# A change to a kernel

A Trainium2 kernel in raw Bass. Each change is traced through the code before it is run; then its result is given, and at the end why.

## The inputs

From the reference program:

~~~python
kernel_name = 'mk_gnn_resnorm_d1_gnn_r8_8d9e11'
_drawn_inputs = setup_inputs
def setup_inputs(seed: int=0):
    np.random.seed(seed)
    _w = jnp.asarray
    def _rec_inputs():
        import jax
        import jax.numpy as jnp
        _gk = jax.random.key(seed)
        x = -0.000202 + 1 * jax.random.normal(jax.random.fold_in(_gk, 1), (6250, 256), jnp.float32)
        src = jax.random.randint(jax.random.fold_in(_gk, 2), (200000,), 0, 6250, jnp.int32)
        dst = jax.random.randint(jax.random.fold_in(_gk, 3), (200000,), 0, 6250, jnp.int32)
        _o = jnp.argsort(dst, stable=True)
        src = src[_o]
        dst = dst[_o]
        return (x, src, dst)
    x, src, dst = _rec_inputs()
    def _L0_gnn_setup():
        import jax, jax.numpy as jnp
        import numpy as np
        N_NODES = 3125
        N_EDGES = 50000
        D = 256
        key = jax.random.key(seed)
        k1, k2, k3, k4, k5 = jax.random.split(key, 5)
        feat = jax.random.normal(k1, (N_NODES, D), dtype=jnp.float32)
        src = jax.random.randint(k2, (N_EDGES,), 0, N_NODES, dtype=jnp.int32)
        dst = jax.random.randint(k3, (N_EDGES,), 0, N_NODES, dtype=jnp.int32)
        a = float(np.sqrt(6.0 / (D + D)))
        W1 = jax.random.uniform(k4, (D, D), minval=-a, maxval=a, dtype=jnp.float32)
        W2 = jax.random.uniform(k5, (D, D), minval=-a, maxval=a, dtype=jnp.float32)
        b = jnp.zeros((D,), dtype=jnp.float32)
        return {'feat': feat, 'W1': W1, 'W2': W2, 'b': b, 'src': src, 'dst': dst}
    _L0_gnn_all = _L0_gnn_setup()
    _L0_gnn_in = {k: v for k, v in _L0_gnn_all.items() if k in ('W1', 'W2', 'b')}
    del _L0_gnn_all
    return {'x': x, 'src': src, 'dst': dst, 'L0_gnn_W1': _L0_gnn_in['W1'], 'L0_gnn_W2': _L0_gnn_in['W2'], 'L0_gnn_b': _L0_gnn_in['b']}
def setup_inputs(seed=0):
    import zlib
    import numpy as np
    out = dict(_drawn_inputs(seed))
    spreads = {'L0_gnn_b': (0.0, 0.8)}
    factors = {'L0_gnn_W2': 5.306}
    for name, (base, spread) in spreads.items():
        noise = np.random.default_rng([zlib.crc32(name.encode()), seed]).standard_normal(out[name].shape)
        drawn = base * np.exp(spread * noise) if base else spread * noise
        out[name] = jnp.asarray(drawn.astype(out[name].dtype))
    for name, factor in factors.items():
        out[name] = (out[name] * factor).astype(out[name].dtype)
    return out
~~~

## The kernel

This version passes the check below. Parts that the changes do not touch are left out, as marked.

~~~python
from contextlib import ExitStack
import concourse.bass as bass
from concourse import mybir
F32 = mybir.dt.float32
F32R = mybir.dt.float32r
BF16 = mybir.dt.bfloat16
I32 = mybir.dt.int32
F16 = mybir.dt.float16
ALU = mybir.AluOpType
ACT = mybir.ActivationFunctionType
AX_X = mybir.AxisListType.X
P = 128
TILES = 8
UNIT = 1
RING = 12
QUARTERS = 4
W = 48
NEAR = 3
LAG = 2
GATHER_BLOCKS = 16
FIRST_SLOT = 14
SLOTS_A_GROUP = (127, 20)
LIST_N = 2
LISTS_W = 5
LIST_STEP = 32
PAD_ID = 8191
PARTS = 3
HALVES = 2
X_CHUNKS = ((0, 2), (2, 8), (8, 14), (14, 20), (20, 26), (26, 32), (32, 38), (38, 44), (44, 49))
STAGE = 3
HT = 16
HI_COLS = 50
HI_RING = 6
G_RING = 3
FIRST_TURNS = 'VVVSVVVSVVS' * 2
LATER_TURNS = 'VGVGVVGVSVGVGVGV'
TABLES_AT = 8
KEYS_AT = 22
TURN_STEP = 2
LAST_SOONER = 2
HOT_WINDOWS = 2
HOT_RING = 3
PAIR_RING = 4
SPAN = 7
BATCH = 4
SLOTS = 8
def build(nc, x, src, dst, w1, w2, bias, src_t, dst_t, starts, spans, out):
    N, D = x.shape
    E = src.shape[0]
    H = D // P
    BLOCKS = -(-N // P)
    BG = GATHER_BLOCKS
    BD = BLOCKS - BG
    ROWS_LAST = N - (BLOCKS - 1) * P
    HIST_GROUPS = -(-E // (P * HT))
    GROUPS = BG * QUARTERS + 1
    TT = HIST_GROUPS * HT
    GT = -(-(GROUPS + 1) // QUARTERS) * QUARTERS * TILES
    WT = LISTS_W
    LISTS_B = P // LIST_N
    WB = -(-LISTS_B // WT)
    HT2 = HOT_WINDOWS * WT
    BATCHES = -(-BD * WB // HOT_WINDOWS)
    SETS = -(-BLOCKS * LISTS_B // P)
    GSETS = BG * LISTS_B // P
    DSETS = SETS - GSETS
    ND0 = BG * P
    LKEYS = LIST_N * BLOCKS
    TAB = DSETS * P
    assert BG * LISTS_B % P == 0 and TAB >= BD * LISTS_B and LKEYS % 2 == 0 and LKEYS <= P
    assert LISTS_W * LKEYS <= 512 and TILES % UNIT == 0
    ROW_CHUNKS = starts.shape[1]
    BELOW_PARTS = ((0, ROW_CHUNKS // 2), (ROW_CHUNKS // 2, ROW_CHUNKS))
    PAIR_PARTS = ((0, 20 * HT), (20 * HT, TT))
    SET_N = P * LIST_N
    assert SET_N & (SET_N - 1) == 0
    assert src_t.shape == (P, TT) and GT * P <= E
    y_dram = nc.dram_tensor("y_parts", [BLOCKS * P, PARTS * D], BF16, kind="Internal").ap()
    ctx = ExitStack()
    with ctx:
        def sb(name, shape, dt):
            return ctx.enter_context(nc.sbuf_tensor(name, shape, dt))
        def sem(name):
            return ctx.enter_context(nc.semaphore(name))
# ... lines 85 to 89 left out
        iota_w = numbers.enter_context(nc.psum_tensor("iota_w", [P, 512], F32))
# ... lines 91 to 96 left out
        rel = sb("rel", [P, GT, 2], F16)
        base_i = sb("base_i", [1, GT // TILES], I32)
        tab = sb("tab", [P, 2, TAB], BF16)
        tab_g = sb("tab_g", [P, GSETS * P], BF16)
        steps_at = sb("steps_at", [P, 2, LIST_N], BF16)
        rs = sb("rs", [P, BLOCKS], F32)
        has = sb("has", [P, BLOCKS], F32)
# ... lines 104 to 124 left out
        def sbt(name, shape, dt):
            return tables.enter_context(nc.sbuf_tensor(name, shape, dt))
# ... lines 127 to 143 left out
        with ph1:
            def sb1(name, shape, dt):
                return ph1.enter_context(nc.sbuf_tensor(name, shape, dt))
# ... lines 147 to 161 left out
            def sbh(name, shape, dt):
                return hist.enter_context(nc.sbuf_tensor(name, shape, dt))
# ... lines 164 to 181 left out
            BX = max(b1 - b0 for b0, b1 in X_CHUNKS)
            stage = sb1("stage", [P, STAGE, BX, PARTS * D], BF16)
            rest = sb1("rest", [P, 2, BX, D], F32)
            def ps1(name, shape):
                return ph1.enter_context(nc.psum_tensor(name, shape, F32))
# ... lines 187 to 198 left out
            CHUNKS = len(X_CHUNKS)
            with nc.Block() as block:
                @block.sync
                def _(sp):
                    sp.dma_start(starts_i[:, :], starts[:, :]).then_inc(s_starts, 16)
                    sp.dma_start(src_i[:, :], src_t[:, :]).then_inc(s_src, 16)
                    sp.dma_start(dst_f[:, :], dst_t[:, 0:GT]).then_inc(s_dst, 16)
                    sp.dma_start(xs[:, 0:BLOCKS - 1, :],
                                 x[0:(BLOCKS - 1) * P, :].rearrange("(c p) d -> p c d", p=P)).then_inc(s_x, 16)
                    sp.wait_ge(s_pad, 1)
                    sp.dma_start(xs[0:ROWS_LAST, BLOCKS - 1, :], x[(BLOCKS - 1) * P:N, :]).then_inc(s_x, 16)
                    sp.dma_start(w1_sb[:, :, :], w1.rearrange("(h p) d -> p h d", p=P)).then_inc(s_w, 16)
                    sp.dma_start(w2_sb[:, :, :], w2.rearrange("(h p) d -> p h d", p=P)).then_inc(s_w, 16)
                    sp.dma_start(bias_sb[:, :], bias.rearrange("(o d) -> o d", o=1).to_broadcast([P, D])
                                 ).then_inc(s_w, 16)
                    for c, (b0, b1) in enumerate(X_CHUNKS):
                        sp.wait_ge(s_p2, c + 1)
                        sp.dma_start(y_dram[b0 * P:b1 * P, :].rearrange("(c p) d -> p c d", p=P),
                                     stage[:, c % STAGE, 0:b1 - b0, :]).then_inc(s_ystore[c % STAGE], 16)
                    sp.wait_ge(s_w, 48)
                @block.gpsimd
                def _(pool):
# ... lines 221 to 260 left out
                    for i, g in enumerate(pooled):
                        pool.wait_ge(s_pairs1, 2 * (sum(g * HT >= t1 for _, t1 in PAIR_PARTS) + 1))
                        if i >= G_RING:
                            pool.wait_ge(s_hist, pooled[i - G_RING] + 1)
# ... lines 265 to 271 left out
                def _(dve):
                    n = [0]
                    def link(ins):
                        n[0] += 1
                        ins.then_inc(s_setup, 1)
                        dve.wait_ge(s_setup, n[0])
# ... lines 278 to 362 left out
                    dve.wait_ge(s_histall, 1)
                    nc.vector.tensor_scalar(deg[:, :], hist_ps[:, 0:BLOCKS], 1.0, None, ALU.max).then_inc(s_deg, 1)
                    dve.wait_ge(s_sqrt, 1)
                    link(nc.vector.reciprocal(rs[:, :], rtmp[:, :]))
# ... lines 367 to 479 left out
                def _(pe):
                    pe.wait_ge(s_iota, 1)
                    for c in range(ROW_CHUNKS):
                        pe.wait_ge(s_below, sum(c >= c1 for _, c1 in BELOW_PARTS) + 1)
                        nc.tensor.matmul(below_ps[:, 0:SETS], starts_below[:, c, :], in_set[:, c, :],
                                         start=(c == 0), stop=False)
# ... lines 486 to 536 left out
        with ph2:
            def sb2(name, shape, dt):
                return ph2.enter_context(nc.sbuf_tensor(name, shape, dt))
            def ps2(name, shape, dt=F32):
                return ph2.enter_context(nc.psum_tensor(name, shape, dt))
            hot = sb2("hot", [P, 2, TILES, W], BF16)
            pairs = sb2("pairs", [P, PAIR_RING, 2, HT2, 2], BF16)
            lo_hot = sb2("lo_hot", [P, HOT_RING, HT2, P], BF16)
            key_hot = sb2("key_hot", [P, HOT_RING, HT2, LKEYS], BF16)
            masks = sb2("masks", [P, 2, 2, LISTS_B, LIST_N], BF16)
            tally = sb2("tally", [P, 3], F32)
            edges = sb2("edges", [P, 1], F32)
# ... lines 549 to 555 left out
            ss = sb2("ss", [P, 2], F32)
            nrm = sb2("nrm", [P, 2], F32)
            inv = sb2("inv", [P, 2], F32)
            stats = sb2("stats", [P, 2, 6], F32)
            mv = sb2("mv", [P, 2, 2], F32)
            veps = sb2("veps", [P, 2], F32)
            std = sb2("std", [P, 2], F32)
            rstd = sb2("rstd", [P, 2], F32)
            counts = sb2("counts", [P, 2, BLOCKS, P], F32R)
            y_rows = sb2("y_rows", [P, RING, UNIT, PARTS * D], BF16)
            gT = sb2("gT", [P, 2 * H, NEAR * P + W], F32)
            grp_ps = ps2("grp_ps", [P, 512])
            win_ps = ps2("win_ps", [P, 2, 512])
            g_ps = ps2("g_ps", [P, 2, 512])
            uvT_ps = ps2("uvT_ps", [P, 512])
            emb_ps = ps2("emb_ps", [P, 512])
            s_zero = sem("s_zero")
            s_rows = [sem(f"s_rows{q}") for q in range(RING)]
            s_hot = sem("s_hot")
            s_used = sem("s_used")
            s_acc = sem("s_acc")
            s_pairs = sem("s_pairs")
            s_lo = sem("s_lo")
            s_win = sem("s_win")
            s_cnt = sem("s_cnt")
            s_dense = sem("s_dense")
            s_lowsum = sem("s_lowsum"); s_whole = sem("s_whole")
            s_gb = sem("s_gb")
            s_near = sem("s_near")
            s_g0 = sem("s_g0")
            s_uv = sem("s_uv"); s_uvT = sem("s_uvT"); s_uvc = sem("s_uvc"); s_prod = sem("s_prod")
            s_emb = sem("s_emb"); s_sq = sem("s_sq"); s_norm = sem("s_norm"); s_v = sem("s_v")
            s_var = sem("s_var"); s_std = sem("s_std"); s_o = sem("s_o")
            s_mask = sem("s_mask"); s_tally = sem("s_tally"); s_flag = sem("s_flag")
            s_xb = [sem("s_xb0"), sem("s_xb1")]
            s_out = [sem("s_out0"), sem("s_out1")]
            GAT = 192
            CW = H * W
            UNITS = TILES // UNIT
            SPLIT = [BLOCKS * i // WB for i in range(WB + 1)]
            DENSE = 1
            WINDOWS = BD * WB
            def lists_of(u):
                c, i = divmod(min(u, WINDOWS), WB)
                return c * LISTS_B + i * WT
            def batch_lists(Q):
                return lists_of(Q * HOT_WINDOWS), lists_of((Q + 1) * HOT_WINDOWS)
            PRODUCTS = (BD + 1) * WB
            PIECES = 26
            ALL = PRODUCTS + PIECES
            ACC_AFTER = 3
            SUMS_AFTER = 4
            EMBED_AFTER = 9
            slots = [FIRST_SLOT + g * SLOTS_A_GROUP[0] // SLOTS_A_GROUP[1] for g in range(GROUPS)]
            slots = [slot + slot % HOT_WINDOWS for slot in slots]
            def group_slot(g):
                return slots[g]
            def last_group(j):
                return min(j * QUARTERS, GROUPS) - 1
            def gathered_from(b):
                at = group_slot(last_group(b + LAG)) + ACC_AFTER
                return at + (WB // 2 - at) % WB
            for b in range(BG):
                at = gathered_from(b)
                for g in range(GROUPS):
                    if at <= slots[g] < at + SUMS_AFTER + 2:
                        slots[g] = at + SUMS_AFTER + 2 + at % HOT_WINDOWS
                    if g >= 1:
                        slots[g] = max(slots[g], slots[g - 1] + 2 * HOT_WINDOWS)
            assert all(b > a for a, b in zip(slots, slots[1:]))
            gathered_at = [gathered_from(b) for b in range(BG)]
            assert not any(at <= slot < at + SUMS_AFTER + 2 for at in gathered_at for slot in slots)
            assert not any(slot % HOT_WINDOWS for slot in slots)
            group_at = {group_slot(g): g for g in range(GROUPS)}
            hot_at = {(group_slot(g - 1) + 1 if g else 0): g for g in range(GROUPS)}
            acc_at = {group_slot(g) + ACC_AFTER: g for g in range(GROUPS)}
            ends = sorted([((d + 2) * WB, DENSE, d) for d in range(BD)] + [(gathered_from(b), 0, b) for b in range(BG)])
            assert all(b[0] - a[0] >= WB // 2 for a, b in zip(ends, ends[1:])) and ends[-1][0] + 16 < ALL
            ends[-1] = (ends[-1][0] - LAST_SOONER,) + ends[-1][1:]
            end_at = {at: n for n, (at, _, _) in enumerate(ends)}
            end_of = {(k, b): n for n, (_, k, b) in enumerate(ends)}
            def ends_due(u, after):
                return [end_at[u - after]] if u - after in end_at else []
            def node_block(n):
                _, k, b = ends[n]
                return b + BG if k == DENSE else b
            couples = sorted((end_of[k, b], k, tuple(range(b, min(b + 2, count))))
                             for k, count in ((0, BG), (DENSE, BD)) for b in range(0, count, 2))
            assert all(at >= i for i, (at, _, _) in enumerate(couples))
            TALLY = len(couples)
            FLAG = TALLY + 1
            def rows_in(n):
                return ROWS_LAST if node_block(n) == BLOCKS - 1 else P
            with nc.Block() as block:
                @block.sync
                def _(sp):
                    def load(n):
                        at, m = node_block(n) * P, rows_in(n)
                        sp.dma_start(xb[0:m, n % 2, :], x[at:at + m, :]).then_inc(s_xb[n % 2], 16)
                    load(0)
                    load(1)
                    for n in range(len(ends)):
                        at, m = node_block(n) * P, rows_in(n)
                        sp.wait_ge(s_o, n + 1)
                        sp.dma_start(out[at:at + m, :], emb[0:m, n % 2, :]).then_inc(s_out[n % 2], 16)
                        if n + 2 < len(ends):
                            load(n + 2)
                    for k in range(2):
                        sp.wait_ge(s_out[k], 16 * len(range(k, len(ends), 2)))
                @block.gpsimd
                def _(pool):
                    def gathers(k):
                        if k >= RING:
                            pool.wait_ge(s_used, k - RING + 1)
                            nc.gpsimd.nop(nofuse=True)
                        for t in range(UNIT):
                            at = k * UNIT + t
                            nc.gpsimd.indirect_dma_start(
                                out=y_rows[:, k % RING, t, :], out_offset=None, in_=y_dram[:, :],
                                in_offset=bass.IndirectOffsetOnAxis(ap=idx_tab[:, at:at + 1], axis=0)
                            ).then_inc(s_rows[k % RING], 16)
                    nc.gpsimd.memset(gT[:, :, :], 0.0)
                    nc.gpsimd.drain().then_inc(s_zero, 1)
                    for i in range(STAGE):
                        pool.wait_ge(s_ystore[i], 16 * len(range(i, CHUNKS, STAGE)))
                    nc.gpsimd.nop(nofuse=True)
                    for k in range(GROUPS * UNITS):
                        gathers(k)
                @block.scalar
                def _(act):
                    def pair_up(Q):
                        if Q >= PAIR_RING:
                            act.wait_ge(s_lo, Q - PAIR_RING + 1)
                        l0, l1 = batch_lists(Q)
                        nc.scalar.copy(pairs[:, Q % PAIR_RING, :, 0:l1 - l0, :],
                                       tab[:, :, l0:l1].unsqueeze(3).to_broadcast([P, 2, l1 - l0, 2])
                                       ).then_inc(s_pairs, 1)
                    def keep_counts(u):
                        c, i = divmod(u, WB)
                        act.wait_ge(s_win, u + 1)
                        if i == 0 and c == 1:
                            for slot in range(STAGE):
                                act.wait_ge(s_ystore[slot], 16 * len(range(slot, CHUNKS, STAGE)))
                        if i == 0 and c >= 2:
                            act.wait_ge(s_dense, c - 1)
                        l0, l1 = lists_of(u) - c * LISTS_B, lists_of(u + 1) - c * LISTS_B
                        nc.scalar.copy(counts[:, c % 2, :, l0 * LIST_N:l1 * LIST_N],
                                       win_ps[:, u % 2, 0:(l1 - l0) * LKEYS].rearrange("p (d s) -> p s d", s=BLOCKS)
                                       ).then_inc(s_cnt, 1)
                    def block_sums(b):
                        j = b + LAG
                        act.wait_ge(s_near, j)
                        if b >= 1:
                            act.wait_ge(s_g0, b)
                        nc.scalar.copy(gb[:, :, :], gT[:, (j % 2) * H:(j % 2) * H + H, 0:P]).then_inc(s_gb, 1)
                    def low_sums(n):
                        _, _, b = ends[n]
                        at = node_block(n)
                        act.wait_ge(s_dense, b + 1)
                        if n >= 1:
# ... lines 716 to 718 left out
                    def copy_uvT(n):
                        act.wait_ge(s_uvT, n + 1)
                        if n >= 1:
                            act.wait_ge(s_prod, n)
                        nc.scalar.copy(uvT[:, :, :], uvT_ps[:, :].rearrange("p (h n) -> p h n", n=P)
                                       ).then_inc(s_uvc, 1)
                    def row_norm(n):
                        e = n % 2
                        act.wait_ge(s_emb, n + 1)
                        read = sum(ends[end_of[0, b]][0] <= ends[n][0] + EMBED_AFTER for b in range(BG))
                        if read:
                            act.wait_ge(s_g0, read)
                        nc.scalar.activation(squares, emb[:, e, :], ACT.Square, accum_out=ss[:, e:e + 1]
                                             ).then_inc(s_sq, 1)
                        act.wait_ge(s_sq, n + 1)
                        nc.scalar.activation(nrm[:, e:e + 1], ss[:, e:e + 1], ACT.Sqrt).then_inc(s_norm, 1)
                    def row_std(n):
                        e = n % 2
                        act.wait_ge(s_var, n + 1)
                        nc.scalar.activation(std[:, e:e + 1], veps[:, e:e + 1], ACT.Sqrt).then_inc(s_std, 1)
                    for Q in range(PAIR_RING):
                        pair_up(Q)
                    for u in range(ALL):
                        if u % HOT_WINDOWS == 0 and u < WINDOWS:
                            for w in range(u, min(u + HOT_WINDOWS, WINDOWS)):
                                keep_counts(w)
                            if u // HOT_WINDOWS + PAIR_RING < BATCHES:
                                pair_up(u // HOT_WINDOWS + PAIR_RING)
                        for n in ends_due(u, 0):
                            if ends[n][1] != DENSE:
                                block_sums(ends[n][2])
                        for n in ends_due(u, 1):
                            if ends[n][1] == DENSE:
                                low_sums(n)
                        for n in ends_due(u, 6):
                            copy_uvT(n)
                        for n in ends_due(u, EMBED_AFTER):
                            row_norm(n)
                        for n in ends_due(u, EMBED_AFTER + 2):
                            row_std(n)
                @block.tensor
                def _(pe):
                    def group(g):
                        pe.wait_ge(s_hot, g + 1)
                        if g >= 1:
                            pe.wait_ge(s_acc, g)
                        read = [end_of[0, b] for b in range(BG) if gathered_at[b] < slots[g]]
                        if read:
                            pe.wait_ge(s_uv, read[-1] + 1)
                        for q in range(UNITS):
                            k = g * UNITS + q
                            pe.wait_ge(s_rows[k % RING], (k // RING + 1) * (16 * UNIT))
                            for h in range(H):
                                for t in range(UNIT):
                                    for m in range(PARTS):
                                        of = m * D + h * P
                                        last = nc.tensor.matmul(grp_ps[:, h * W:(h + 1) * W],
                                                                y_rows[:, k % RING, t, of:of + P],
                                                                hot[:, g % 2, q * UNIT + t, :],
                                                                start=(q == 0 and h == 0 and t == 0 and m == 0),
                                                                stop=(q == UNITS - 1 and t == UNIT - 1 and m == PARTS - 1),
                                                                skip_group_check=True)
                            last.then_inc(s_used, 1)
                    def window(u):
                        Q = u // HOT_WINDOWS
                        if u % HOT_WINDOWS == 0:
                            pe.wait_ge(s_lo, Q + 1)
                        if u >= 2:
                            pe.wait_ge(s_cnt, u - 1)
                        for t in range(lists_of(u + 1) - lists_of(u)):
                            of = lists_of(u) - batch_lists(Q)[0] + t
                            last = nc.tensor.matmul(win_ps[:, u % 2, t * LKEYS:(t + 1) * LKEYS],
                                                    lo_hot[:, Q % HOT_RING, of, :],
                                                    key_hot[:, Q % HOT_RING, of, :], start=True, stop=True)
                        last.then_inc(s_win, 1)
                    def product(u):
                        c, i = u // WB - 1, u % WB
                        if i == 0:
                            pe.wait_ge(s_cnt, (c + 1) * WB)
                            if c >= 2:
                                pe.wait_ge(s_uv, end_of[DENSE, c - 2] + 1)
                        for s in range(SPLIT[i], SPLIT[i + 1]):
                            last = nc.tensor.matmul(g_ps[:, c % 2, :], counts[:, c % 2, s, :], yp[:, s, :],
                                                    start=(s == 0), stop=(s == BLOCKS - 1))
                        if i == WB - 1:
                            last.then_inc(s_dense, 1)
                    def turn_sums(b):
                        pe.wait_ge(s_gb, b + 1)
                        if b >= 1:
                            pe.wait_ge(s_uv, end_of[0, b - 1] + 1)
                        pe.wait_ge(s_acc, sum(slot <= gathered_at[b] for slot in slots))
                        for h in range(H):
                            last = nc.tensor.transpose(grp_ps[:, GAT + h * P:GAT + (h + 1) * P], gb[:, h, :], ident[:, :])
                        last.then_inc(s_g0, 1)
                    def turn_uv(n):
                        pe.wait_ge(s_uv, n + 1)
                        if n >= 1:
                            pe.wait_ge(s_uvc, n)
                        for i in range(2):
                            for h in range(H):
                                last = nc.tensor.transpose(uvT_ps[:, (i * H + h) * P:(i * H + h + 1) * P],
                                                           uv[:, i, h * P:(h + 1) * P], ident[:, :])
                        last.then_inc(s_uvT, 1)
                    def weights(n):
                        pe.wait_ge(s_uvc, n + 1)
                        if n >= 1:
                            pe.wait_ge(s_emb, n)
                        if n < TALLY:
                            pe.wait_ge(s_mask, n + 1)
                            for j, _ in enumerate(couples[n][2]):
                                for i, sign in enumerate((ones_b, minus_b)):
                                    nc.tensor.matmul(emb_ps[:, D + j:D + j + 1],
                                                     masks[:, j, i, :, :].rearrange("p l k -> p (l k)"), sign[:, :],
                                                     start=(i == 0), stop=(i == 1))
                        if n == FLAG:
                            pe.wait_ge(s_tally, 1)
                            nc.tensor.matmul(emb_ps[0:1, D:D + 1], edges[:, :], ones_f[:, :], start=True, stop=True)
                        for i, w in enumerate((w1_sb, w2_sb)):
                            for h in range(H):
                                last = nc.tensor.matmul(emb_ps[:, 0:D], uvT[:, i * H + h, :], w[:, h, :],
                                                        start=(i == 0 and h == 0), stop=(i == 1 and h == H - 1))
                        last.then_inc(s_prod, 1)
                    for u in range(ALL):
                        if u in group_at:
                            group(group_at[u])
                        if u % HOT_WINDOWS == 0 and u < WINDOWS:
                            for w in range(u, min(u + HOT_WINDOWS, WINDOWS)):
                                window(w)
                        if WB <= u < PRODUCTS:
                            product(u)
                        for n in ends_due(u, 1):
                            if ends[n][1] != DENSE:
                                turn_sums(ends[n][2])
                        for n in ends_due(u, 5):
                            turn_uv(n)
                        for n in ends_due(u, 7):
                            weights(n)
                @block.vector
                def _(dve):
                    def one_hots(g):
                        if g >= 2:
                            dve.wait_ge(s_used, (g - 1) * UNITS)
                        nc.vector.tensor_tensor(
                            hot[:, g % 2, :, :].rearrange("p t (c two) -> p t c two", two=2),
                            iota_ps[:, 0:W].rearrange("p (c two) -> p c two", two=2).unsqueeze(1)
                            .to_broadcast([P, TILES, W // 2, 2]),
                            rel[:, g * TILES:(g + 1) * TILES, :].unsqueeze(2).to_broadcast([P, TILES, W // 2, 2]),
                            ALU.is_equal).then_inc(s_hot, 1)
# ... lines 867 to 879 left out
                    def move_on(j):
                        if j > LAG + 1:
                            dve.wait_ge(s_gb, j - 1 - LAG)
                        dve.wait_ge(s_acc, last_group(j) + 1)
                        keep = (NEAR - 1) * P + W
                        new, old = slice((j % 2) * H, (j % 2) * H + H), slice(((j + 1) % 2) * H, ((j + 1) % 2) * H + H)
                        nc.vector.tensor_copy(gT[:, new, 0:keep], gT[:, old, P:P + keep])
                        nc.vector.memset(gT[:, new, keep:], 0.0).then_inc(s_near, 1)
                    def place_hots(Q, k):
                        dve.wait_ge(s_pairs, Q + 1)
                        cols, hots = ((LKEYS, key_hot), (P, lo_hot))[k]
                        l0, l1 = batch_lists(Q)
                        tiles = l1 - l0
                        last = nc.vector.tensor_tensor(
                            hots[:, Q % HOT_RING, 0:tiles, :].rearrange("p t (c two) -> p t c two", two=2),
                            iota_bps[:, 0:cols].rearrange("p (c two) -> p c two", two=2).unsqueeze(1)
                            .to_broadcast([P, tiles, cols // 2, 2]),
                            pairs[:, Q % PAIR_RING, k, 0:tiles, :].unsqueeze(2).to_broadcast([P, tiles, cols // 2, 2]),
                            ALU.is_equal)
                        if k == 1:
                            last.then_inc(s_lo, 1)
                    links = [0]
                    def link(ins):
                        links[0] += 1
                        ins.then_inc(s_v, 1)
                        dve.wait_ge(s_v, links[0])
                    def sums(n):
                        _, k, b = ends[n]
                        e, at = n % 2, node_block(n)
                        if k == DENSE:
                            dve.wait_ge(s_lowsum, b + 1)
                        else:
                            dve.wait_ge(s_g0, b + 1)
                        dve.wait_ge(s_xb[e], (n // 2 + 1) * 16)
                        if n >= 1:
                            dve.wait_ge(s_uvT, n)
                        if k == DENSE:
                            nc.vector.scalar_tensor_tensor(out=uv[:, 1, :], in0=g_ps[:, b % 2, 0:D],
                                                           scalar=rs[:, at:at + 1], in1=low_sum,
                                                           op0=ALU.mult, op1=ALU.add).then_inc(s_whole, 1)
                            dve.wait_ge(s_whole, b + 1)
                            nc.vector.tensor_tensor(uv[:, 0, :], uv[:, 1, :], xb[:, e, :], ALU.add)
                            nc.vector.tensor_tensor(uv[:, 1, :], uv[:, 1, :], xb[:, e, :], ALU.mult).then_inc(s_uv, 1)
                        else:
                            g_in = grp_ps[:, GAT:GAT + D]
                            nc.vector.scalar_tensor_tensor(out=uv[:, 0, :], in0=g_in, scalar=rs[:, at:at + 1],
                                                           in1=xb[:, e, :], op0=ALU.mult, op1=ALU.add)
                            nc.vector.scalar_tensor_tensor(out=uv[:, 1, :], in0=g_in, scalar=rs[:, at:at + 1],
                                                           in1=xb[:, e, :], op0=ALU.mult, op1=ALU.mult).then_inc(s_uv, 1)
                    def list_masks(n):
                        if n >= 1:
                            dve.wait_ge(s_prod, n)
                        _, k, blocks = couples[n]
                        keys = tab[:, 0, :] if k == DENSE else tab_g
                        for j, b in enumerate(blocks):
                            last = nc.vector.tensor_tensor(
                                masks[:, j, :, :, :],
                                keys[:, b * LISTS_B:(b + 1) * LISTS_B].unsqueeze(1).unsqueeze(3)
                                .to_broadcast([P, 2, LISTS_B, LIST_N]),
                                steps_at[:, :, :].unsqueeze(2).to_broadcast([P, 2, LISTS_B, LIST_N]), ALU.is_ge)
                        last.then_inc(s_mask, 1)
                    def in_degrees(n):
                        if n < TALLY:
# ... lines 943 to 945 left out
                            link(nc.vector.tensor_scalar(has[:, at], emb_ps[:, D:D + len(blocks)], 0.0, None, ALU.is_gt))
                        if n == TALLY:
                            nc.vector.reduce_sum(tally[:, 0:1], degrees[:, :], axis=AX_X)
                            nc.vector.reduce_sum(tally[:, 1:2], degrees[:, BG:], axis=AX_X)
# ... lines 950 to 953 left out
                        if n == FLAG:
                            nc.vector.tensor_scalar(general[0:1, :], emb_ps[0:1, D:D + 1], reached[0:1, 0:1],
                                                    float(2 * E + GROUPS), ALU.add, ALU.not_equal).then_inc(s_flag, 1)
                    def embed(n):
                        e, at = n % 2, node_block(n)
                        dve.wait_ge(s_prod, n + 1)
                        in_degrees(n)
                        if n >= 2:
                            dve.wait_ge(s_out[e], n // 2 * 16)
                        link(nc.vector.scalar_tensor_tensor(out=emb[:, e, :], in0=emb_ps[:, 0:D], scalar=has[:, at:at + 1],
                                                            in1=bias_sb[:, :], op0=ALU.mult, op1=ALU.add))
                        nc.vector.scalar_tensor_tensor(out=emb[:, e, :], in0=emb[:, e, :], scalar=0.01,
                                                       in1=emb[:, e, :], op0=ALU.mult, op1=ALU.max).then_inc(s_emb, 1)
                    def residual(n):
                        e = n % 2
                        dve.wait_ge(s_norm, n + 1)
                        link(nc.vector.tensor_scalar(nrm[:, e:e + 1], nrm[:, e:e + 1], 1e-12, None, ALU.max))
                        link(nc.vector.reciprocal(inv[:, e:e + 1], nrm[:, e:e + 1]))
                        link(nc.vector.scalar_tensor_tensor(out=emb[:, e, :], in0=emb[:, e, :], scalar=inv[:, e:e + 1],
                                                            in1=xb[:, e, :], op0=ALU.mult, op1=ALU.add))
                        link(nc.vector.bn_stats(stats[:, e, :], emb[:, e, :]))
                        nc.vector.nop(nofuse=True)
                        link(nc.vector.bn_aggr(mv[:, e, :], stats[:, e, :]))
                        nc.vector.tensor_scalar(veps[:, e:e + 1], mv[:, e, 1:2], 1e-5, None, ALU.add).then_inc(s_var, 1)
                    def layer_norm(n):
                        e = n % 2
                        dve.wait_ge(s_std, n + 1)
                        link(nc.vector.reciprocal(rstd[:, e:e + 1], std[:, e:e + 1]))
                        nc.vector.tensor_scalar(emb[:, e, :], emb[:, e, :], mv[:, e, 0:1], rstd[:, e:e + 1],
                                                ALU.subtract, ALU.mult).then_inc(s_o, 1)
                    for Q in range(2):
                        place_hots(Q, 0)
                        place_hots(Q, 1)
                    for u in range(ALL):
                        if u < WINDOWS and u // HOT_WINDOWS + 2 < BATCHES:
                            Q, k = u // HOT_WINDOWS + 2, u % HOT_WINDOWS
                            if k == 0 and u >= HOT_WINDOWS:
                                dve.wait_ge(s_win, u)
                            place_hots(Q, k)
                        if u in hot_at:
                            one_hots(hot_at[u])
                        for n in ends_due(u, SUMS_AFTER):
                            sums(n)
                            if n < TALLY:
                                list_masks(n)
                        if u in acc_at:
                            accumulate(acc_at[u])
                            g = acc_at[u] + 1
                            if g % QUARTERS == 0:
                                move_on(g // QUARTERS)
                            if g == GROUPS:
                                move_on(BG + 1)
                        for n in ends_due(u, EMBED_AFTER):
                            embed(n)
                        for n in ends_due(u, EMBED_AFTER + 2):
                            residual(n)
                        for n in ends_due(u, EMBED_AFTER + 5):
                            layer_norm(n)
        numbers.close()
        ph3 = ExitStack()
        with ph3:
            def sb3(name, shape, dt):
                return ph3.enter_context(nc.sbuf_tensor(name, shape, dt))
            def ps3(name, shape):
                return ph3.enter_context(nc.psum_tensor(name, shape, F32))
            PASSES = BLOCKS // SPAN
            NODES = SPAN * P
            LISTS = next(n for n in range(P, 0, -1) if E % n == 0 and E // n % (SLOTS * BATCH) == 0)
            EDGES = E // LISTS
            TURNS = EDGES // (SLOTS * BATCH)
            LINKS3 = 8
            assert PASSES * SPAN == BLOCKS
            p_src = sb3("p_src", [P, EDGES], I32)
            p_dsti = sb3("p_dsti", [P, EDGES], I32)
# ... lines 1028 to 1071 left out
            def rows_of(p, i):
                return ROWS_LAST if isinstance(p, int) and p * SPAN + i == BLOCKS - 1 else P
            def when_general(engine):
                flag = engine.value_load(general[0:1, 0:1], min_val=0, max_val=1)
                return engine.If(flag > 0)
            with nc.Block() as block:
                @block.sync
                def _(sp):
                    with when_general(nc.sync):
                        sp.wait_ge(q_pad, 1)
                        sp.dma_start(p_src[0:LISTS, :], src.rearrange("(q e) -> q e", e=EDGES)).then_inc(q_edges, 16)
                        sp.dma_start(p_dsti[0:LISTS, :], dst.rearrange("(q e) -> q e", e=EDGES)).then_inc(q_edges, 16)
                        sp.wait_ge(q_edges, 32)
                        def stores(p):
                            for i in range(SPAN):
                                at = p * (SPAN * P) + i * P
                                n = rows_of(p, i)
                                sp.dma_start(p_x[0:n, :], x[bass.ds(at, n), :]).then_inc(q_x, 16)
                                sp.wait_ge(q_out, p * SPAN + (i + 1))
                                sp.dma_start(out[bass.ds(at, n), :], p_out[0:n, :]).then_inc(q_done, 16)
                                sp.wait_ge(q_done, (p * SPAN + (i + 1)) * 16)
                                sp.sem_inc(q_stored, 1)
                        sp.sem_inc(q_stored, 1)
                        run_passes(nc.sync, stores)
                @block.gpsimd
                def _(pool):
                    with when_general(nc.gpsimd):
                        nc.gpsimd.memset(p_src[:, :], 0)
                        nc.gpsimd.memset(p_dsti[:, :], PAD_ID)
                        nc.gpsimd.memset(p_x[:, :], 0.0)
                        nc.gpsimd.drain().then_inc(q_pad, 1)
                        nc.gpsimd.iota(p_iotai[:, :], pattern=[[1, NODES]], base=0,
                                       channel_multiplier=0).then_inc(q_iota, 1)
                        def gathers(turn, n, slot, t):
                            pool.wait_ge(q_num, n + 1)
                            nc.gpsimd.nop(nofuse=True)
                            pool.wait_ge(q_batch, n + 1)
                            nc.gpsimd.nop(nofuse=True)
                            for k in range(BATCH):
                                nc.gpsimd.indirect_dma_start(
                                    out=p_rows[:, slot, k, :], out_offset=None, in_=y_dram[:, :],
                                    in_offset=bass.IndirectOffsetOnAxis(ap=p_rownum[:, slot, k:k + 1], axis=0)
                                ).then_inc(q_rows[slot], 16)
                        run_passes(nc.gpsimd, lambda p: run_batches(nc.gpsimd, p, gathers))
                @block.scalar
                def _(act):
                    with when_general(nc.scalar):
                        act.wait_ge(q_edges, 32)
                        def numbers(turn, n, slot, t):
                            act.wait_ge(q_batch, n + 1)
                            nc.scalar.copy(p_rownum[:, slot, :],
                                           p_src[:, bass.ds(t * (SLOTS * BATCH) + slot * BATCH, BATCH)]
                                           ).then_inc(q_num, 1)
                        def ends(p):
                            run_batches(nc.scalar, p, numbers)
                            for i in range(SPAN):
                                n = p * SPAN + i
                                act.wait_ge(q_turned, n + 1)
                                nc.scalar.copy(p_uvT[:, :, :], turn_ps[:, :].rearrange("p (h n) -> p h n", n=P)
                                               ).then_inc(q_uvT, 1)
                                act.wait_ge(q_emb, n + 2)
                                nc.scalar.activation(p_y[:, :], p_emb[:, :], ACT.Square, accum_out=p_ss[:, :]
                                                     ).then_inc(q_sq, 1)
                                act.wait_ge(q_sq, n + 1)
                                nc.scalar.activation(p_norm[:, :], p_ss[:, :], ACT.Sqrt).then_inc(q_norm, 1)
                                act.wait_ge(q_var, n + 1)
                                nc.scalar.activation(p_std[:, :], p_veps[:, :], ACT.Sqrt).then_inc(q_std, 1)
                        run_passes(nc.scalar, ends)
                @block.tensor
                def _(pe):
                    with when_general(nc.tensor):
                        def batch(turn, n, slot, t):
                            pe.wait_ge(q_rows[slot], turn * (16 * BATCH) + 16 * BATCH)
                            pe.wait_ge(q_hot, n + 1)
                            for k in range(BATCH):
# ... lines 1147 to 1182 left out
                def _(dve):
                    with when_general(nc.vector):
                        def one_hots(turn, n, slot, t):
                            dve.wait_ge(q_batch, n + (SLOTS - 1))
                            for k in range(BATCH):
                                last = nc.vector.tensor_scalar(
                                    p_hot[:, slot % 2, k, :], p_iota[:, :],
                                    p_dst[:, bass.ds(t * (SLOTS * BATCH) + (slot * BATCH + k), 1)], None, ALU.is_equal)
                            last.then_inc(q_hot, 1)
                        def link(ins, n, at):
                            ins.then_inc(q_v, 1)
                            dve.wait_ge(q_v, n * LINKS3 + at)
                        def ends(p):
                            run_batches(nc.vector, p, one_hots)
                            dve.wait_ge(q_sums, p + 1)
                            for i in range(SPAN):
# ... lines 1199 to 1210 left out
                                nc.vector.scalar_tensor_tensor(
                                    out=p_emb[:, :], in0=p_emb[:, :], scalar=0.01, in1=p_emb[:, :],
                                    op0=ALU.mult, op1=ALU.max).then_inc(q_emb, 1)
                                dve.wait_ge(q_norm, n + 1)
                                link(nc.vector.tensor_scalar(p_norm[:, :], p_norm[:, :], 1e-12, None, ALU.max), n, 2)
# ... lines 1216 to 1241 left out
_INS = ['x', 'src', 'dst', 'L0_gnn_W1', 'L0_gnn_W2', 'L0_gnn_b']
def kernel(**inputs):
# ... lines 1244 to 1249 left out
    for name in _INS:
        a = _np.ascontiguousarray(inputs[name])
        arrays[f"in_{name}_dram"] = a
        args.append(nc.dram_tensor(f"in_{name}_dram", a.shape, _mybir.dt.from_np(a.dtype), kind="ExternalInput").ap())
    edges = {k: _np.asarray(inputs[k]) for k in ('src', 'dst')}
    E = edges['src'].shape[0]
# ... lines 1256 to 1263 left out
    for name, a in (('src_t', padded['src'].reshape(tiles, P).T),
# ... lines 1265 to 1268 left out
        args.append(nc.dram_tensor(f"in_{name}_dram", a.shape, _mybir.dt.from_np(a.dtype), kind="ExternalInput").ap())
    shape = tuple(inputs['x'].shape)
    args.append(nc.dram_tensor("out_0_dram", shape, _mybir.dt.float32, kind="ExternalOutput").ap())
# ... lines 1272 to 1275 left out
~~~

## The check

Each version is built for the chip and then run in the instruction-level simulator with its race detector on. The run must end, and the outputs must be finite and agree with the reference within bounds. A version can fail by a data race, a semaphore race, a deadlock, NaN or inf, wrong values, a read of memory that it has not written, or a refusal by the build. The simulator fills memory that was never written with NaN and refuses most reads of bytes that still belong to an earlier tile.

## Change 1, to the kernel above

~~~diff
--- before.py
+++ after.py
@@ -11,17 +11,17 @@
 AX_X = mybir.AxisListType.X
 P = 128
 TILES = 8
-UNIT = 1
-RING = 12
+UNIT = 2
+RING = 7
 QUARTERS = 4
 W = 48
 NEAR = 3
 LAG = 2
 GATHER_BLOCKS = 16
-FIRST_SLOT = 14
-SLOTS_A_GROUP = (127, 20)
+FIRST_SLOT = 16
+SLOTS_A_GROUP = (765, 100)
 LIST_N = 2
-LISTS_W = 5
+WINDOW_LISTS = (5, 4, 4) * 4 + (4, 4, 4)
 LIST_STEP = 32
 PAD_ID = 8191
 PARTS = 3
@@ -37,10 +37,10 @@
 TABLES_AT = 8
 KEYS_AT = 22
 TURN_STEP = 2
-LAST_SOONER = 2
-HOT_WINDOWS = 2
-HOT_RING = 3
-PAIR_RING = 4
+LAST_SOONER = 3
+HOT_WINDOWS = 3
+HOT_RING = 2
+PAIR_RING = 3
 SPAN = 7
 BATCH = 4
 SLOTS = 8
@@ -56,11 +56,10 @@
     GROUPS = BG * QUARTERS + 1
     TT = HIST_GROUPS * HT
     GT = -(-(GROUPS + 1) // QUARTERS) * QUARTERS * TILES
-    WT = LISTS_W
-    LISTS_B = P // LIST_N
-    WB = -(-LISTS_B // WT)
-    HT2 = HOT_WINDOWS * WT
-    BATCHES = -(-BD * WB // HOT_WINDOWS)
+    LISTS_B = sum(WINDOW_LISTS)
+    WB = len(WINDOW_LISTS)
+    HT2 = max(sum(WINDOW_LISTS[i:i + HOT_WINDOWS]) for i in range(0, WB, HOT_WINDOWS))
+    BATCHES = BD * WB // HOT_WINDOWS
     SETS = -(-BLOCKS * LISTS_B // P)
     GSETS = BG * LISTS_B // P
     DSETS = SETS - GSETS
@@ -68,7 +67,7 @@
     LKEYS = LIST_N * BLOCKS
     TAB = DSETS * P
     assert BG * LISTS_B % P == 0 and TAB >= BD * LISTS_B and LKEYS % 2 == 0 and LKEYS <= P
-    assert LISTS_W * LKEYS <= 512 and TILES % UNIT == 0
+    assert LISTS_B * LIST_N == P and max(WINDOW_LISTS) * LKEYS <= 512 and WB % HOT_WINDOWS == 0 and TILES % UNIT == 0
     ROW_CHUNKS = starts.shape[1]
     BELOW_PARTS = ((0, ROW_CHUNKS // 2), (ROW_CHUNKS // 2, ROW_CHUNKS))
     PAIR_PARTS = ((0, 20 * HT), (20 * HT, TT))
@@ -565,10 +564,10 @@
             y_rows = sb2("y_rows", [P, RING, UNIT, PARTS * D], BF16)
             gT = sb2("gT", [P, 2 * H, NEAR * P + W], F32)
             grp_ps = ps2("grp_ps", [P, 512])
-            win_ps = ps2("win_ps", [P, 2, 512])
+            win_ps = ps2("win_ps", [P, HOT_WINDOWS, 512])
             g_ps = ps2("g_ps", [P, 2, 512])
             uvT_ps = ps2("uvT_ps", [P, 512])
-            emb_ps = ps2("emb_ps", [P, 512])
+            emb_ps = uvT_ps
             s_zero = sem("s_zero")
             s_rows = [sem(f"s_rows{q}") for q in range(RING)]
             s_hot = sem("s_hot")
@@ -597,7 +596,7 @@
             WINDOWS = BD * WB
             def lists_of(u):
                 c, i = divmod(min(u, WINDOWS), WB)
-                return c * LISTS_B + i * WT
+                return c * LISTS_B + sum(WINDOW_LISTS[:i])
             def batch_lists(Q):
                 return lists_of(Q * HOT_WINDOWS), lists_of((Q + 1) * HOT_WINDOWS)
             PRODUCTS = (BD + 1) * WB
@@ -605,9 +604,9 @@
             ALL = PRODUCTS + PIECES
             ACC_AFTER = 3
             SUMS_AFTER = 4
-            EMBED_AFTER = 9
+            EMBED_AFTER = 10
             slots = [FIRST_SLOT + g * SLOTS_A_GROUP[0] // SLOTS_A_GROUP[1] for g in range(GROUPS)]
-            slots = [slot + slot % HOT_WINDOWS for slot in slots]
+            slots = [slot + -slot % HOT_WINDOWS for slot in slots]
             def group_slot(g):
                 return slots[g]
             def last_group(j):
@@ -619,7 +618,7 @@
                 at = gathered_from(b)
                 for g in range(GROUPS):
                     if at <= slots[g] < at + SUMS_AFTER + 2:
-                        slots[g] = at + SUMS_AFTER + 2 + at % HOT_WINDOWS
+                        slots[g] = at + SUMS_AFTER + 2 + -(at + SUMS_AFTER + 2) % HOT_WINDOWS
                     if g >= 1:
                         slots[g] = max(slots[g], slots[g - 1] + 2 * HOT_WINDOWS)
             assert all(b > a for a, b in zip(slots, slots[1:]))
@@ -700,7 +699,7 @@
                             act.wait_ge(s_dense, c - 1)
                         l0, l1 = lists_of(u) - c * LISTS_B, lists_of(u + 1) - c * LISTS_B
                         nc.scalar.copy(counts[:, c % 2, :, l0 * LIST_N:l1 * LIST_N],
-                                       win_ps[:, u % 2, 0:(l1 - l0) * LKEYS].rearrange("p (d s) -> p s d", s=BLOCKS)
+                                       win_ps[:, u % HOT_WINDOWS, 0:(l1 - l0) * LKEYS].rearrange("p (d s) -> p s d", s=BLOCKS)
                                        ).then_inc(s_cnt, 1)
                     def block_sums(b):
                         j = b + LAG
@@ -754,7 +753,7 @@
                             copy_uvT(n)
                         for n in ends_due(u, EMBED_AFTER):
                             row_norm(n)
-                        for n in ends_due(u, EMBED_AFTER + 2):
+                        for n in ends_due(u, EMBED_AFTER + 3):
                             row_std(n)
                 @block.tensor
                 def _(pe):
@@ -783,11 +782,11 @@
                         Q = u // HOT_WINDOWS
                         if u % HOT_WINDOWS == 0:
                             pe.wait_ge(s_lo, Q + 1)
-                        if u >= 2:
-                            pe.wait_ge(s_cnt, u - 1)
+                        if u >= HOT_WINDOWS:
+                            pe.wait_ge(s_cnt, u - HOT_WINDOWS + 1)
                         for t in range(lists_of(u + 1) - lists_of(u)):
                             of = lists_of(u) - batch_lists(Q)[0] + t
-                            last = nc.tensor.matmul(win_ps[:, u % 2, t * LKEYS:(t + 1) * LKEYS],
+                            last = nc.tensor.matmul(win_ps[:, u % HOT_WINDOWS, t * LKEYS:(t + 1) * LKEYS],
                                                     lo_hot[:, Q % HOT_RING, of, :],
                                                     key_hot[:, Q % HOT_RING, of, :], start=True, stop=True)
                         last.then_inc(s_win, 1)
@@ -813,7 +812,7 @@
                     def turn_uv(n):
                         pe.wait_ge(s_uv, n + 1)
                         if n >= 1:
-                            pe.wait_ge(s_uvc, n)
+                            pe.wait_ge(s_emb, n)
                         for i in range(2):
                             for h in range(H):
                                 last = nc.tensor.transpose(uvT_ps[:, (i * H + h) * P:(i * H + h + 1) * P],
@@ -821,8 +820,6 @@
                         last.then_inc(s_uvT, 1)
                     def weights(n):
                         pe.wait_ge(s_uvc, n + 1)
-                        if n >= 1:
-                            pe.wait_ge(s_emb, n)
                         if n < TALLY:
                             pe.wait_ge(s_mask, n + 1)
                             for j, _ in enumerate(couples[n][2]):
@@ -981,14 +978,14 @@
                         link(nc.vector.reciprocal(rstd[:, e:e + 1], std[:, e:e + 1]))
                         nc.vector.tensor_scalar(emb[:, e, :], emb[:, e, :], mv[:, e, 0:1], rstd[:, e:e + 1],
                                                 ALU.subtract, ALU.mult).then_inc(s_o, 1)
-                    for Q in range(2):
+                    for Q in range(HOT_RING):
                         place_hots(Q, 0)
                         place_hots(Q, 1)
                     for u in range(ALL):
-                        if u < WINDOWS and u // HOT_WINDOWS + 2 < BATCHES:
-                            Q, k = u // HOT_WINDOWS + 2, u % HOT_WINDOWS
-                            if k == 0 and u >= HOT_WINDOWS:
-                                dve.wait_ge(s_win, u)
+                        if u < WINDOWS and u % HOT_WINDOWS < 2 and u // HOT_WINDOWS + HOT_RING < BATCHES:
+                            Q, k = u // HOT_WINDOWS + HOT_RING, u % HOT_WINDOWS
+                            if k == 0:
+                                dve.wait_ge(s_win, u + HOT_WINDOWS)
                             place_hots(Q, k)
                         if u in hot_at:
                             one_hots(hot_at[u])
@@ -1005,9 +1002,9 @@
                                 move_on(BG + 1)
                         for n in ends_due(u, EMBED_AFTER):
                             embed(n)
-                        for n in ends_due(u, EMBED_AFTER + 2):
+                        for n in ends_due(u, EMBED_AFTER + 3):
                             residual(n)
-                        for n in ends_due(u, EMBED_AFTER + 5):
+                        for n in ends_due(u, EMBED_AFTER + 6):
                             layer_norm(n)
         numbers.close()
         ph3 = ExitStack()
~~~

### Trace

1. The diff, hunk by hunk.
 - Constants: `UNIT` 2, `RING` 7, `FIRST_SLOT` 16, `SLOTS_A_GROUP` (765, 100), `WINDOW_LISTS`, `LAST_SOONER` 3, `HOT_WINDOWS` 3, `HOT_RING` 2, `PAIR_RING` 3.
 - Derived shapes: `LISTS_B`, `WB`, `HT2`, `BATCHES`, and one assert.
 - PSUM: `win_ps` gets three banks and `emb_ps` becomes `uvT_ps`.
 - `lists_of`, `EMBED_AFTER` 10, and rounding of `slots` up to multiples of 3.
 - `keep_counts` and `window`: bank index `u % HOT_WINDOWS`, with a new `s_cnt` wait.
 - `turn_uv` waits on `s_emb`; `weights` loses that wait.
 - `row_std`/`residual` move to +3 and `layer_norm` to +6.
 - `place_hots` ring is 2, waiting `s_win` for `u + HOT_WINDOWS`.

2. Shapes. `WINDOW_LISTS` has 12 + 3 = 15 entries and sums to 52 + 12 = 64, so `LISTS_B` = 64 and `WB` = 15. N = 6250 gives `BLOCKS` = 49, `BD` = 33, `WINDOWS` = 495, `BATCHES` = 165, `HT2` = 13. `LKEYS` = 98 and 5·98 = 490 fits 512. Asserts: 64·2 = 128, 15 % 3 = 0, 8 % 2 = 0. All hold.

3. Space. The PSUM allocated through `ps2` before is grp 1 + win 2 + g 2 + uvT 1 + emb 1 = 7; now 1 + 3 + 2 + 1 = 7. SBUF per partition: `y_rows` goes 18432 to 21504, `lo_hot` 7680 to 6656, `key_hot` 5880 to 5096, `pairs` 320 to 312. The net is +1256 bytes. The full total cannot be formed because allocations are left out.

4. Gather ring. `gathers(k)` waits `s_used >= k - 6` for k >= 7. `UNITS` = 4, 65·4 = 260 trips, and `last.then_inc(s_used, 1)` fires once per unit. The two DMAs of a unit add 32 to one semaphore, and the reader waits `(k // RING + 1) * (16 * UNIT)` = 32 at k = 0, 64 at k = 7. Only full totals are awaited, and slot reuse is gated by `s_used`, so partial counts are not mistaken for completion. k = 259 uses slot 0 with total 38·32 = 1216. This closes.

5. Windows. Does `window(u)` overwrite an unread bank? Window 3 waits `s_cnt >= 1`, which is the copy of window 0 from bank 0. Window 494 waits 492, the copy of window 491. Closed by `pe.wait_ge(s_cnt, u - HOT_WINDOWS + 1)`.
 - Hot ring: at u = 0 the Vector engine waits `s_win >= 3` before writing Q = 2 over Q = 0, whose readers are windows 0..2. At u = 486 it waits 489 before Q = 164 overwrites Q = 162.
 - Cycle here? PE at time u needs `s_lo` for Q = u/3, placed initially or at Vector time u − 5, and `s_cnt` up to u, kept at ScalarE time u − 3. No cycle.
 - Pairs: `pair_up(3)` waits `s_lo >= 1`, after both placements of Q = 0. This closes.

6. Alias `emb_ps = uvT_ps`. Transposes fill all 512 columns, then `copy_uvT` reads and raises `s_uvc`. `weights(n)` waits `s_uvc >= n + 1` before overwriting. `embed(n)` reads, then raises `s_emb`, and `turn_uv(n+1)` waits `s_emb >= n + 1`. Products begin with `start=(i == 0 and h == 0)`, so stale written-bits are cleared over the bank, as the Trainium skill's PSUM page describes for `first_mm`. The mask sums finish before that and their data remains. The rest of `in_degrees` is partly left out; the printed reads precede `s_emb` on the Vector queue. The alias adds no ordering gap.

7. Schedule of group slots. Initial slots are 16 + floor(7.65g), rounded up to a multiple of 3. `gathered_from` gives times equal to 7 mod 15. Running the adjustments:
 - b = 0: slot 7 = 69, at = 82; slot 9 = 84 moves to 90.
 - Middle, b = 7: slot 35 = 285, at = 292.
 - b = 12: slot 55 = 438, at = 442; slot 56 moves to 450, 57 to 456, 58 to 462, 59 stays 468.
 - b = 13: at = 472; slot 60 = 477 moves to 480, 61 to 486, 62 = 492, 63 = 498.
 - b = 14: 498 + 3 = 501, 501 % 15 = 6, at = 502. Slot 64 = 507 lies in [502, 508) and moves to 510.
 - b = 15: 513 % 15 = 3, at = 517.
 The slot asserts hold: spacing is at least 6 and each moved slot lands on at + 8.

8. Ends. Dense ends are (d + 2)·15 = 30, ..., 495, 510. The tail sorts as 495 (n = 45), 502 (n = 46), 510 (n = 47), 517 (n = 48). Gaps 7, 8, 7 meet `>= WB // 2` = 7, and 517 + 16 = 533 < `ALL` = 536. Then `LAST_SOONER` = 3 makes the last end 514.

9. Does the earlier final end break the order of `turn_uv`? PE has `turn_uv(47)` at 515, `weights(47)` at 517 and `turn_uv(48)` at 519, waiting `s_emb >= 48` from Vector `embed(47)` at 520. That embed needs `s_prod >= 48` from PE 517 and nothing from PE 519. `copy_uvT(48)` at ScalarE 520 precedes `row_norm(47)`, which `embed(47)` does not need. No cycle from these waits alone.

10. Does the earlier final end break the `xb` load order? `sums(48)` falls at 514 + `SUMS_AFTER` = 518. It executes `dve.wait_ge(s_xb[e], (n // 2 + 1) * 16)` = `s_xb[0] >= 400`, that is 25 loads into slot 0: n = 0, 2, ..., 48. `load(48)` is issued by the sync loop at its n = 46, behind `sp.wait_ge(s_o, n + 1)` = 47. The 47th increment of `s_o` comes from `layer_norm(46)`, the only incrementing function, called at 502 + `EMBED_AFTER + 6` = 518.

11. Order within Vector time u = 518: the loop issues `for n in ends_due(u, SUMS_AFTER): sums(n)` first, and `for n in ends_due(u, EMBED_AFTER + 6): layer_norm(n)` last. So the Vector queue stops in `sums(48)` waiting for `load(48)`. The sync queue waits for `s_o` 47, which sits behind that wait on the Vector queue. The cycle is certain.
 - Before the change, with a tail two ends apart by `WB` = 13: 13 − 2 + 4 = 15 against `EMBED_AFTER + 5` = 14, one step clear. Now 15 − 3 + 4 = 16 against 16.
 - Ordinary trips have end(n+2) − end(n) = 15 or more, giving 19 > 16, so only the tail is caught.

12. Weighing: the window rings, gather totals and PSUM alias close on their waits. The tail cycle is independent of timing: `sums(48)` needs `load(48)`, which needs `layer_norm(46)`, which follows `sums(48)` in one in-order queue. No earlier fault was found, so the forecast is a deadlock near the end of the second phase.

Verdict before the run: it deadlocks (chance of passing: 3 in 100).

### Result

The version deadlocked.

~~~text
DeadlockException: Deadlock detected!
simulate(): machine quiescent with 13 timeline(s) still parked — deadlock:
  Core 0: DVE waits for PE, PE waits for DVE.
  The program has branches, so an instruction said to be still to come may never run.
  Core 0: DVE is stuck at I-17285 (EventSemaphore, just before kernel.py:890): s_win (Sem185) is 174 and must be >= 177. PE I-10284 (Matmult, kernel.py:789) would add 1, but comes 7 instructions after I-10276, where PE is stuck; 320 more instructions would add to it.
  Core 0: PE is stuck at I-10276 (Matmult, kernel.py:810): s_acc (Sem182) is 20 and must be >= 21. DVE I-17299 (TensorTensor, kernel.py:875) would add 1, but comes 7 instructions after I-17285, where DVE is stuck; 44 more instructions would add to it.
  Core 0: SP is stuck at I-3226 (DMACopy, kernel.py:659): s_o (Sem203) is 12 and must be >= 13. DVE I-17352 (Tens
~~~

## Trying a fix

The Vector engine (DVE) needs `s_win` 177, PE needs `s_acc` 21; the cut SP line needs `s_o` 13. The new `dve.wait_ge(s_win, u + HOT_WINDOWS)` gives 177 at u = 174, for windows PE issues at its own 174. For b = 3, group 19 is at slot 162, so `gathered_at` is 172; group 20 is at 171. PE enters `turn_sums(3)` at 173 and awaits 21 sums, but `accumulate(20)` comes at 174, after `place_hots`. Before, the wait was only for `u`. Any slot at `gathered_at` - 1 does this. The accumulation must precede the window wait; moving `place_hots` below it covers every such slot and keeps the guard on `grp_ps`. Step 11's later cycle, `sums(48)` against `layer_norm(46)`, also stands: `LAST_SOONER` 3 puts both at 518, 2 separates them.

~~~diff
--- before.py
+++ after.py
@@ -38,5 +38,5 @@
 KEYS_AT = 22
 TURN_STEP = 2
-LAST_SOONER = 3
+LAST_SOONER = 2
 HOT_WINDOWS = 3
 HOT_RING = 2
@@ -983,9 +983,4 @@
                         place_hots(Q, 1)
                     for u in range(ALL):
-                        if u < WINDOWS and u % HOT_WINDOWS < 2 and u // HOT_WINDOWS + HOT_RING < BATCHES:
-                            Q, k = u // HOT_WINDOWS + HOT_RING, u % HOT_WINDOWS
-                            if k == 0:
-                                dve.wait_ge(s_win, u + HOT_WINDOWS)
-                            place_hots(Q, k)
                         if u in hot_at:
                             one_hots(hot_at[u])
@@ -1001,4 +996,9 @@
                             if g == GROUPS:
                                 move_on(BG + 1)
+                        if u < WINDOWS and u % HOT_WINDOWS < 2 and u // HOT_WINDOWS + HOT_RING < BATCHES:
+                            Q, k = u // HOT_WINDOWS + HOT_RING, u % HOT_WINDOWS
+                            if k == 0:
+                                dve.wait_ge(s_win, u + HOT_WINDOWS)
+                            place_hots(Q, k)
                         for n in ends_due(u, EMBED_AFTER):
                             embed(n)
~~~

At 174 `accumulate(20)` now frees `turn_sums(3)`, and PE reaches windows 174 to 176 before the Vector engine waits for them. `place_hots` still runs six trips before its windows, and the work moved ahead of it needs only earlier PE trips. The final end becomes 515, so `sums(48)` at 519 follows `layer_norm(46)` at 518. No space or slot changes. The remaining risk is a race around the `emb_ps` alias or left-out lines, so a pass is likely. Chance of passing: 86 in 100.

The patched version passed the check.

The run confirms that the two edits together cure the stop at 174 and leave no tail cycle; neither was tested alone, and no chip ran it. `place_hots` now also queues behind `sums` and `accumulate`, and the last end comes one trip later. Moving slots off `gathered_at` - 1 is another place. "six trips before its windows" is true for k = 0; k = 1 runs five before. The patch lets PE reach windows 174 to 176 while the Vector engine waits for them; it does not order them "before" that wait begins. The body of `accumulate` is left out, so the run, not the printed lines, bears out that it needs only earlier PE trips.

## Why change 1 failed

The deciding rule comes from the code: each engine issues its list in order, and a wait deadlocks when its only source sits behind another wait that needs the first engine to move on. Before the change, the window wait named only windows of earlier PE trips.

The tail follows the same rule through a third queue: Vector awaits a load that sync issues only after a Vector increment behind that wait. One trip of slack protected it before, as step 11 counts.

A chip would hang too, since ScalarE and VectorE queues are strict FIFO by the Trainium skill's tensor-engine page and PE's reordering only pulls weight loads ahead.

The trace in hindsight. The outcome was foreseen by a cause other than the one that stopped the run: steps 10 and 11 name a tail cycle, while the run stopped earlier.

Step 5 is false: "No cycle." It tested `s_lo` and `s_cnt`, but not the `s_acc` wait in `turn_sums`.

Step 12 is false where it says that the window rings "close on their waits", and so in its forecast, "a deadlock near the end of the second phase"; "No earlier fault was found" reports a search that missed one. The first stop is at 174 of 536.

Step 7 is loose in one clause, "each moved slot lands on at + 8". That holds for slots moved out of a window, 56 and 60 for example, but 57, 58 and 61 were pushed on by the spacing rule to 456, 462 and 486. The slot asserts still hold.

The tail cycle of steps 10 and 11 recounts correctly. No run showed it, since the earlier stop hides it, and the patched version removes it before it can show.

To carry over. When a wait is changed to ask for later work of another engine, as a shallower ring does here with windows of the same trip, list every wait of that engine up to that work and check that none of them needs, directly or through a third engine, something that the waiting engine issues behind the new wait. Do this at each trip where the periodic schedules meet, here `turn_sums` at 173 and `accumulate` at 174.
